# A change to a kernel

A Trainium2 kernel in raw Bass. Each change is traced through the code before it is run; then its result is given, and at the end why.

## The inputs

From the reference program:

~~~python
kernel_name = 'mk_gnn_ffn_d2_gnn_r8_9377a1'
~~~

The reference program's inputs, by name, type and shape:

~~~text
x: float32 [6250, 256]
src: int32 [100000]
dst: int32 [100000]
edge_weight: float32 [100000]
L0_gnn_w_nbr: float32 [256, 256]
L0_gnn_w_own: float32 [256, 256]
L0_gnn_bias: float32 [256]
L0_ffn_Wr: float32 [256, 8]
L0_ffn_br: float32 [8]
L0_ffn_ln_g: float32 [8, 256]
L0_ffn_ln_b: float32 [8, 256]
L0_ffn_W1: float32 [8, 256, 1024]
L0_ffn_b1: float32 [8, 1024]
L0_ffn_W2: float32 [8, 1024, 256]
L0_ffn_b2: float32 [8, 256]
L1_gnn_W: float32 [3, 256, 256]
L1_gnn_b: float32 [3, 256]
L1_gnn_gamma: float32 [3, 256]
L1_gnn_beta: float32 [3, 256]
L1_ffn_W_fx: float32 [256, 512]
L1_ffn_b_fx: float32 [512]
L1_ffn_W_x: float32 [256, 512]
L1_ffn_b_x: float32 [512]
L1_ffn_W_slice: float32 [64, 64]
L1_ffn_b_slice: float32 [64]
L1_ffn_W_q: float32 [64, 64]
L1_ffn_W_k: float32 [64, 64]
L1_ffn_W_v: float32 [64, 64]
L1_ffn_W_out: float32 [512, 256]
L1_ffn_b_out: float32 [256]
L1_ffn_temperature: float32 [1, 8, 1, 1]
~~~

## The kernel

This version passes the check below. Parts that the changes do not touch are left out, as marked.

~~~python
from contextlib import ExitStack
import concourse.bass as bass
from concourse import mybir
P = 128
F32 = mybir.dt.float32
BF16 = mybir.dt.bfloat16
F32R = mybir.dt.float32r
U8 = mybir.dt.uint8
I32 = mybir.dt.int32
U32 = mybir.dt.uint32
ALU = mybir.AluOpType
ACT = mybir.ActivationFunctionType
# ... lines 13 to 22 left out
ET = -(-E // P)
# ... lines 24 to 37 left out
LOADS = 8
AW = D + 1
FAR = 1 << 27
NE = 8
HID = 1024
HJ = HID // P
BR = 2 * P
COLS = (2 * N + NE * (P - 1)) // P
SINGLES = NE + (COLS - NE) % 2
WHOLE = (COLS - SINGLES) // 2
NBLK = WHOLE + SINGLES
SLOTS = COLS * P
FIVE = WHOLE // SINGLES
LAYERS = 3
TPB = 2
LAG = 3
BATCHES = NB - LAG + 1
TAIL = NT - (NB - LAG) * TPB
HEADS = 8
DH = 64
GS = 64
PAIRS = HEADS // 2
PRM = KD + KD + HJ
G = 4
EG = -(-ET // G)
HOTS, LEAD = 8, 6
HEADS_W = HEADS * GS
GB, GP = 8, 2
LOW = P // 4
EP = -(-ET // GP)
RG = 16
MAXDEG = 48
CHAINS = 2
PC = 7
PT = NT // PC
AB, CV = 4, 3
ORDER = (0, 1, 2, 3, 4, 5, 6)
AHEAD_MM = 40
EARLY = (16, 44)
LATE = 56
PLACED = 1
SEEN, SHIFTS, COUNTING = 48, 4, (4, 12, 19, 25)
SLACK = 12
LANES, DOUBTS, ASIDE = 6, 21, 5
SHIFT = 10
class Pass:
    def __init__(self, f, end, late, apart, ahead, lead):
        self.F, self.END, self.LATE = f, end, late
        self.AHEAD, self.LEAD = ahead, lead
        self.TD = 16 * f - 8
        self.GT = ET - self.TD
        self.GG = -(-self.GT // GB)
        self.MM, self.PIECES = f * NT, f * PT
        self.EACH = [landed(self.GT, self.GT, RG, x) for x in range(RG // Q)]
        out = [(t, 2, 16 * (t + 2) + 2 * GB) for t in range(f, NT - 2, 2)]
        taken = [at for _, _, at in out]
        for t in range(0, f, 2):
            n = min(2, f - t)
            at = self.bucket_done(t + n - 1) + late
            while min(abs(at - x) for x in taken) < apart:
                at += 1
            out.append((t, n, at))
            taken.append(at)
        self.GROUPS = sorted(out, key=lambda a: a[2]) + [(NT - 2, 2, ET + 2)]
        self.FIRST = [sum(n for _, n, _ in self.GROUPS[:k]) for k in range(len(self.GROUPS) + 1)]
        ats = [at for _, _, at in self.GROUPS]
        assert min(b - a for a, b in zip(ats, ats[1:])) >= apart
    def quota(self, s):
        if s >= self.END:
            return self.MM
        at = max(s - self.TD - self.LEAD + 1, 0)
        return min(self.MM, self.AHEAD + -(-at * (self.MM - self.AHEAD) // (self.END - self.TD - self.LEAD)))
    def bucket_done(self, i):
        return min(s for s in range(self.TD, ET) if self.quota(s) >= NT * (i + 1))
    def group_of(self, t):
        return next(k for k, (a, n, _) in enumerate(self.GROUPS) if a <= t < a + n)
    def tiles_of(self, h):
        return range(h * GB, min(h * GB + GB, self.GT))
    def rows_of(self, h):
        return -(-len(self.tiles_of(h)) // GP) * LOW
# ... lines 118 to 124 stand in the diff
GGM = -(-GM // GB)
PIECES = WIDE.PIECES
BUCKET = 20
CELLS = P * NT * P
assert CELLS <= 1 << BUCKET
MOVED = 32
LT, TURN = 19, 4
RINGED = {1: FN + 1, 2: FN + 1, 3: FN}
RELOADED = FN + 1
assert LT == FN - TURN and RELOADED % 2 == 0
PARTS = [(c, a, z) for c in ORDER for a, z in ((0, 3), (3, 5), (5, 7))]
def slot(l, t):
    return LT + t % TURN if t < RINGED[l] else t
def earlier(l):
    done = [PASSES[j] for j in range(1, l)]
    return (sum(p.GT for p in done), sum(p.GG for p in done), sum(p.PIECES for p in done), sum(p.F for p in done))
def build(nc, ins, out, dram):
    with ExitStack() as top:
        def sb(name, shape, dt=F32, ctx=top):
            return ctx.enter_context(nc.sbuf_tensor(name, shape, dt))
        def pb(name, ctx, shape=(P, 512), dt=F32):
            return ctx.enter_context(nc.psum_tensor(name, list(shape), dt))
        def sem(name):
            return top.enter_context(nc.semaphore(name))
        def here():
            return -(-nc.sbuf_base // 32) * 32
        c = dict(ident=sb("ident", [P, P]), eps=sb("eps", [P, 1]), valid=sb("valid", [P, NT]), acc_at=here(), ACC=sb("ACC", [P, NT + 1, AW]),
                 mvx=sb("mvx", [P, NT, 2]), rsx=sb("rsx", [P, NT]))
        with ExitStack() as g:
            c.update(
                lane=sb("lane", [P, P], F32, g), x_at=here(), X=sb("X", [P, NT, D], F32, g),
                ones_row=sb("ones_row", [P, NT], F32, g),
                src_at=here(), step_src=sb("step_src", [P, STEPS + R], I32, g), step_dst=sb("step_dst", [P, STEPS + AHEAD], F32, g),
                step_w=sb("step_w", [P, STEPS], F32, g), step_off=sb("step_off", [P, STEPS], I32, g),
                dinv=sb("dinv", [P, NT], F32, g), apart=sb("apart", [P, 1], I32, g),
                mask=sb("mask", [P, 2, EG], F32, g), step_low=sb("step_low", [P, GM], F32, g), target=sb("target", [P, GGM], F32, g),
                mv=sb("mv", [P, NT, 2], F32, g), rs=sb("rs", [P, NT], F32, g),
            )
            c["ring"] = gather_ring(dram["table"], sem)
            c.update(s_clear=sem("a_clear"), s_x2=sem("a_x2"), s_hd=sem("a_hd"),
                     s_moved=[sem(f"a_moved{k}") for k in range(NG)])
            c["moe_at"] = here()
            moe = dict(
                wt=sb("moe_w", [P, 2, NT], F32, g), pos=sb("moe_pos", [P, 2, NT], I32, g), inv=sb("moe_inv", [P, COLS], I32, g),
                put=sb("moe_put", [P, COLS], I32, g),
                expert=sb("moe_expert", [P, NBLK], I32, g), top=sb("moe_top", [P, NT, 2], F32, g),
                idx=sb("moe_idx", [P, NT, 2], U32, g), prm=sb("moe_prm", [P, NE, PRM], F32, g),
            )
            prologue(nc, ins, dram, c, sb, pb, sem)
            c["place_at"] = here()
            d = dict(place=sb("place_d", [P, TD], I32, g), one=sb("one_d", [P, TD], U8, g), s_ed=sem("d_ed"), s_ix=sem("d_ix"),
                     s_acc=[sem(f"d_acc{k}") for k in range(CHAINS)])
            apart = nc.values_load(c["apart"][0:1, 0:1], min_val=0, max_val=1,
                                   skip_runtime_bounds_check_because="it is the minimum of 1 and a count")
            with nc.If(apart > 0):
                general_lists(nc, ins, dram, c, sb, pb)
            first_steps(nc, ins, dram, c, moe, d, sb, pb, sem)
            mixture(nc, ins, dram, c, moe, d, sb, pb, sem)
            convolutions(nc, ins, out, dram, c, moe, d, sb, pb, sem)
def prologue(nc, ins, dram, c, sb, pb, sem):
    with ExitStack() as ctx:
        xn = sb("xn_a", [P, 4 * TG, D], F32, ctx)
        zero = sb("zero_a", [P, D], F32, ctx)
        stat = sb("stat_a", [P, TG, 6], F32, ctx)
        sd = sb("sd_a", [P, NT], F32, ctx)
        src_t = sb("src_t", [P, EC, P], I32, ctx)
        dst_t = sb("dst_t", [P, EC, P], I32, ctx)
        w_t = sb("w_t", [P, EC, P], F32, ctx)
        src_f = sb("src_f", [P, EC, P], F32, ctx)
        dst_f = sb("dst_f", [P, EC, P], F32, ctx)
        dcol = sb("dcol", [P, EC * P], F32, ctx)
        lane_i = sb("lane_i_a", [P, 2, ET], I32, ctx)
        low_i = dst_t[:, :, :].rearrange("p c e -> p (c e)")
        turned_d, turned_s = (t[:, :, :].rearrange("p c e -> p (c e)") for t in (dst_f, src_f))
        pairs, wide = turned_d[:, 0:EP], turned_s[:, 0:EP - 1]
        aside = turned_s[:, EP:EP + TD - TM]
        base = turned_d[:, EP:EP + 2 * GGM].rearrange("p (k g) -> p k g", k=2)
        now_i = sb("now_i", [FL, FW + 2], I32, ctx)
        falls = sb("falls", [FL, FW], F32, ctx)
        deg_i = sb("deg_i", [P, 2, TD], I32, ctx)
# ... lines 205 to 445 left out
    pos_i, number, cnt, tot, off, before, now, stage, pW, pC, dst_i, ones = (t[k] for k in (
        "pos_i", "number", "cnt", "tot", "off", "before", "now", "stage", "pW", "pC", "dst_i", "ones"))
# ... lines 448 to 593 left out
def step_lists(nc, dram, c, sb, pb, own):
# ... lines 595 to 597 left out
    with ExitStack() as ctx:
# ... lines 599 to 694 left out
        def _(pe):
# ... lines 696 to 698 left out
            for k in range(EC):
                pe.wait_ge(s_sel, k + 1)
                for q, lst in enumerate((src_f, dst_f, w_f, tile_f)):
# ... lines 702 to 846 left out
def add_group(c, v, bank, g, off, width):
    acc = c["ACC"][:, :, :].rearrange("p t d -> p (t d)")
    for k, lanes in enumerate((acc[:, 0:NT * AW], acc[:, AW:(NT + 1) * AW])):
# ... lines 850 to 1334 left out
        before = sb("before", [P, P], F32, ctx)
# ... lines 1336 to 1781 left out
def convolutions(nc, ins, out, dram, c, moe, d, sb, pb, sem):
    with ExitStack() as ctx:
# ... lines 1784 to 1823 left out
        with nc.Else():
            with ExitStack() as own:
                b.update(z=sb("z_h", [P, 2, D], F32, own), xin=sb("xin_h", [P, 2, D], F32, own),
                         xt=sb("xt_h", [P, 2, D], F32, own))
                d.update(rows=sb("rows_h", [P, RG, D], F32, own), hot=sb("hot_h", [P, 2 * GB, LOW], F32, own),
                         mid=c["step_off"][:, 256:256 + 2 * D].bitcast(F32).rearrange("p (k d) -> p k d", k=2), spread=place,
                         piece=[nc.alloc_sbuf_tensor_at(f"piece_h{k}", [P, PC, P], U8, offset=at) for k, at in enumerate(
# ... lines 1831 to 1926 left out
def combine(nc, ins, dram, c, moe, d, b, e, q, bank, sb, sem):
    w, vec, xin, xt, pT, pM = b["w"], b["vec"], b["xin"], b["xt"], b["pT"], b["pM"]
    with ExitStack() as ctx:
# ... lines 1930 to 1938 left out
        def _(sp):
# ... lines 1940 to 1948 left out
            for k, name in enumerate(("L1_gnn_b", "L1_gnn_gamma", "L1_gnn_beta")):
# ... lines 1950 to 2079 left out
def fold_sync(sp, ins, e, f):
# ... lines 2081 to 2083 left out
    for n, name in enumerate(("L1_ffn_W_slice", "L1_ffn_W_q", "L1_ffn_W_k", "L1_ffn_W_v")):
# ... lines 2085 to 2195 left out
                    v.scalar_tensor_tensor(out=z[:, u, :], in0=z[:, u, :], scalar=rs[:, u:u + 1], in1=row(2, l),
                                           op0=ALU.mult, op1=ALU.add).then_inc(q["z3"], 1)
            with v.Fori(1, LAYERS) as l:
                steps_vector(nc, c, r, v, b["pS"], D, l)
                v.wait_ge(r["s_add"], (l + 1) * STEPS + OH)
                settle(v)
                with v.Fori(0, NG) as g:
                    v.wait_ge(q["xin"], l * NT + g * TG)
                    epilogue(l - 1, g)
            steps_vector(nc, c, r, v, b["pS"], D, LAYERS)
            v.wait_ge(r["s_add"], (LAYERS + 1) * STEPS + OH)
            v.wait_ge(c["s_x2"], 16 * NG + 16)
            with v.Fori(0, NG) as g:
                epilogue(LAYERS - 1, g)
                v.wait_ge(q["z3"], (LAYERS - 1) * NT + g * TG + TG)
                for u in range(TG):
                    t = g * TG + u
                    v.scalar_tensor_tensor(out=c["ACC"][:, t, 0:D], in0=z[:, u, :], scalar=0.0, in1=c["X"][:, t, :],
                                           op0=ALU.max, op1=ALU.add).then_inc(q["zz"], 1)
                result_moments(v, c, b, q, g * TG, TG)
def layers_hybrid(nc, ins, dram, c, b, d, e, q):
    z, vec, xin, xt, stat, mv, sd, rs = (b[k] for k in ("z", "vec", "xin", "xt", "stat", "mv", "sd", "rs"))
    bank = d["bank"]
    pD = bank[6:8]
    pT, pM = ([bank[k][:, 0:D], bank[k][:, D:2 * D]] for k in (4, 5))
    pL, pU = bank[4], bank[5]
    pS = [bank[k][:, a * D:(a + 1) * D] for k in (1, 3) for a in range(2)]
    r = c["ring"]
    tables = [dram["table"], dram["table1"], dram["table2"]]
    BEFORE = [landed(ET, ET, R, x) for x in range(RG // Q)]
    TAB = 16 * NG
    TILES = len(WIDE.GROUPS)
    assert all(len(p.GROUPS) == TILES for p in PASSES.values())
    PIECED = sum(p.PIECES for p in PASSES.values())
    LAST_OF = NARROW.GROUPS
    FLUSH = ET - 3
    TURNS, LOGITS, WEIGHTS = 12, 14, 29
    BEHIND = {1: 6, 2: 6, LAYERS: 8}
    SOFTMAX, SUMMED, NEXT = 24, 29, 6
    def dinv(t):
        return c["dinv"][:, t:t + 1]
    def sums_bank(l, m):
        return bank[0 if l == LAYERS else m % 2]
    def lanes_bank(l, m):
        return bank[2 if l == LAYERS else 2 + m % 2]
    def landed_before(l, x):
        return BEFORE[x] + sum(PASSES[j].EACH[x] for j in range(1, l))
    def used(l, s):
        return earlier(l)[2] + PASSES[l].quota(s) // PC
    def piece_of(n):
        l = next(j for j in PASSES if n < earlier(j + 1)[2])
        return n - earlier(l)[2]
    def turned_by(s):
        return sum(1 for _, _, at in LAST_OF if at + TURNS < s)
    def weighed_by(s):
        return sum(1 for _, n, at in LAST_OF for u in range(n) if at + WEIGHTS + NEXT * u <= s)
    def un_of(k, u):
        return e["un"][k % 2 * 2 + u]
    def weights_view(a):
        return a.rearrange("(p t) n -> p t n", p=P)
    def group_at(l, t):
        return PASSES[l].GROUPS[PASSES[l].group_of(t)][2]
    def parted():
        out = {}
        for l in range(1, LAYERS):
            p, steps = PASSES[l], []
            for j, g in enumerate(ORDER):
                at = min(s for s in range(p.TD, ET) if p.quota(s) >= p.MM - (PT - 1 - j) * PC) + 2
                ready = max(group_at(l, t) + (16 if t < RELOADED else 13) + BEHIND[l] for t in range(g * PC, g * PC + PC))
                steps.append(max([at, ready] + [x + 3 for x in steps[-1:]]))
            out[l] = [x + k for x in steps for k in range(3)]
        return out
    SPLIT = parted()
    NP = len(PARTS)
    both = d["parts"]
    def part(k):
        g, a, z = PARTS[k]
        return g * PC + a, g * PC + z
    BACK = [k for k in range(NP) if part(k)[0] < RELOADED]
    assert all(part(k)[1] <= RELOADED for k in BACK)
# ... lines 2276 to 2281 stand in the diff
    def nth_back(l, k):
        return (l - 1) * len(BACK) + BACK.index(k)
    FINAL, BACKED = (RAW[x][1] + 16 * len(range(x, LOADED, 3)) for x in (1, 2))
    def part_of(t):
        return next(k for k in range(NP) if part(k)[0] <= t < part(k)[1])
    def stored(l, t):
        return TAB + 16 * (TILES * (l - 1) + PASSES[l].group_of(t) + 1)
    FINALS = [k for k, (t, _, _) in enumerate(LAST_OF) if t < FN]
    def converted(l, s):
        return min(used(l, s - 1 - BEHIND[l]) + CV, PIECED)
    with nc.Block() as block:
        @block.sync
        def _(sp):
            def piece(n):
                i, k = piece_of(n) // PT, ORDER[n % PT]
                if n >= AB:
                    sp.wait_ge(d["s_conv"], n - AB + 1)
                sp.dma_start(d["piece"][n % AB][:, :, :], dense_piece(dram, i, k)).then_inc(d["s_piece"][n % AB], 16)
            def store(l, k):
                t, n, _ = PASSES[l].GROUPS[k]
                table = tables[l].rearrange("(t p) d -> p t d", p=P)
                sp.wait_ge(q["h"], l * NT + PASSES[l].FIRST[k + 1])
                sp.wait_ge(q["tab"], TAB + 16 * (TILES * (l - 1) + k))
                x = slot(l, t)
                sp.dma_start(table[:, t:t + n, :], c["ACC"][:, x:x + n, 0:D]).then_inc(q["tab"], 16)
            def rows_back(l, k):
                a, z = part(k)
                table = tables[l].rearrange("(t p) d -> p t d", p=P)
                sp.wait_ge(d["s_used"], earlier(l + 1)[2] - PT + 1 + k // 3)
                sp.wait_ge(q["tab"], max(stored(l, t) for t in range(a, z)))
                n = nth_back(l, k)
                if n >= 3:
                    sp.wait_ge(*back(n - 3))
                sp.dma_start(both.place(a, z), table[:, a:z, :]).then_inc(back(n)[0], 16)
                if l == LAYERS - 1 and a <= FN < z:
                    sp.wait_ge(*back(LOADED - 4))
                    sp.dma_start(c["ACC"][:, FN, 0:D], table[:, FN, :]).then_inc(back(LOADED - 1)[0], 16)
            def final(k):
                t, n, _ = LAST_OF[k]
                sp.wait_ge(q["zz"], 3 * NARROW.FIRST[k] + n)
                sp.wait_ge(d["s_final"], FINAL + 16 * FINALS.index(k))
                x = slot(LAYERS, t)
                sp.dma_start(dram["x2"].rearrange("(p t) d -> p t d", p=P)[:, t:t + n, :], c["ACC"][:, x:x + n, 0:D]).then_inc(d["s_final"], 16)
            def finals_back():
                sp.wait_ge(d["s_final"], FINAL + 16 * len(FINALS))
                sp.wait_ge(e["s_un"], NARROW.FIRST[FINALS[-1] + 1])
                sp.dma_start(c["ACC"][:, 0:FN, 0:D], dram["x2"].rearrange("(p t) d -> p t d", p=P)[:, 0:FN, :]).then_inc(d["s_back"], 16)
            def residual(k):
                t, n, _ = LAST_OF[k]
                if k >= 2:
                    sp.wait_ge(q["zz"], 3 * NARROW.FIRST[k - 1])
                sp.wait_ge(c["s_x2"], 16 * (NG + k))
                sp.dma_start((xin, xt)[k % 2][:, 0:n, :], dram["x2"].rearrange("(p t) d -> p t d", p=P)[:, t:t + n, :]).then_inc(c["s_x2"], 16)
            def weights(k):
                t, n, _ = LAST_OF[k]
                for u in range(n):
                    o = NARROW.FIRST[k] + u
                    sp.wait_ge(e["s_swt"], o + 1)
                    sp.wait_ge(e["s_kept"], 16 * o)
                    sp.dma_start(weights_view(dram["sw"])[:, t + u, :], e["stage"][o % 2]).then_inc(e["s_kept"], 16)
            loaded = 0
            for l, p in PASSES.items():
                for s in range(p.TD, ET):
                    while loaded < min(used(l, s - 1 - BEHIND[l]) + AB + CV - 1 if s > p.TD else earlier(l)[2] + AB, PIECED):
                        piece(loaded)
                        loaded += 1
                    for k, (t, n, at) in enumerate(p.GROUPS):
                        if l < LAYERS and s == at + 14 + BEHIND[l]:
                            store(l, k)
                        if l == LAYERS and s == at - 12:
                            if k == 0:
                                sp.wait_ge(q["M"], LAYERS * NT + 1)
                            residual(k)
                        if l == LAYERS and s == at + 12 and k in FINALS:
                            final(k)
                        if l == LAYERS and s == at + WEIGHTS + 10:
                            weights(k)
                    for k in BACK:
                        if l < LAYERS and s == SPLIT[l][k]:
                            rows_back(l, k)
                if l < LAYERS:
                    for k, (t, n, at) in enumerate(p.GROUPS):
# ... lines 2364 to 2368 left out
            for k, (_, _, at) in enumerate(LAST_OF):
# ... lines 2370 to 2386 left out
        def _(pe):
# ... lines 2388 to 2454 left out
            def node_turns(k):
                _, n, _ = LAST_OF[k]
                pe.wait_ge(e["s_un"], NARROW.FIRST[k] + n)
# ... lines 2458 to 2464 left out
            def node_logits(k, u):
                o = NARROW.FIRST[k] + u
# ... lines 2467 to 2471 left out
            def node_weights(k, u):
                o = NARROW.FIRST[k] + u
# ... lines 2474 to 2482 left out
            def sliced(s):
                for k, (_, n, at) in enumerate(LAST_OF):
# ... lines 2485 to 2492 left out
            for l, p in PASSES.items():
# ... lines 2494 to 2496 left out
                for i in range(p.GT):
# ... lines 2498 to 2503 left out
                    if l < LAYERS:
                        for k, (_, _, at) in enumerate(p.GROUPS):
# ... lines 2506 to 2512 left out
                if l < LAYERS:
                    for k, (_, _, at) in enumerate(p.GROUPS):
# ... lines 2515 to 2525 left out
        def _(act):
# ... lines 2527 to 2566 left out
            for l in range(1, LAYERS):
                p = PASSES[l]
                for s in range(p.TD, ET + 30):
                    for k, (_, _, at) in enumerate(p.GROUPS):
# ... lines 2571 to 2578 left out
                    for k in range(NP):
                        if s == FIRSTS[l][k]:
                            first_parts(l, k)
                    conversions(converted(l, min(s, ET)))
            def result_root(k):
                t, n, _ = LAST_OF[k]
                act.wait_ge(q["zz"], 3 * NARROW.FIRST[k + 1])
                act.wait_ge(e["s_rsx"], k)
                act.activation(e["sdx"][:, 0:n], c["mvx"][:, t:t + n, 1], ACT.Sqrt, bias=c["eps"][:, 0:1]).then_inc(e["s_sdx"], 1)
            def turned(k):
                _, n, _ = LAST_OF[k]
                act.wait_ge(e["s_T"], k + 1)
                act.activation(e["ut"][:, 0:n, :].rearrange("p u d -> p (u d)"), pU[:, 0:n * D], ACT.Copy).then_inc(e["s_ut"], 1)
            def exponentials(k, u):
                act.wait_ge(e["s_sub"], NARROW.FIRST[k] + u + 1)
                act.activation(e["zs"][:, u, :], e["zs"][:, u, :], ACT.Exp).then_inc(e["s_exp"], 1)
            def turned_weights(k, u):
                o = NARROW.FIRST[k] + u
                act.wait_ge(e["s_W"], o + 1)
                if o >= 2:
                    act.wait_ge(e["s_kept"], 16 * (o - 1))
                act.activation(e["stage"][o % 2], pU[:, :], ACT.Copy).then_inc(e["s_swt"], 1)
            for s in range(NARROW.TD, ET + WEIGHTS + 18):
                for k, (_, n, at) in enumerate(LAST_OF):
                    if s == at + 3:
                        root(LAYERS, k)
                    if s == at + 12:
                        result_root(k)
                    if s == at + TURNS + 8:
                        turned(k)
                    for u in range(n):
                        if s == at + SOFTMAX + 2 + NEXT * u:
                            exponentials(k, u)
                        if s == at + WEIGHTS + 8 + NEXT * u:
                            turned_weights(k, u)
                conversions(converted(LAYERS, min(s, ET)))
        @block.vector
        def _(v):
            def row(k, l):
                return vec[:, k, l - 1, :]
            def hots(l, h):
                tiles = PASSES[l].tiles_of(h)
                n, x = len(tiles), PASSES[l].TD - TM + tiles[0]
                v.tensor_tensor(d["hot"][:, h % 2 * GB:h % 2 * GB + n, :],
                                c["lane"][:, 0:LOW].rearrange("p (o l) -> p o l", o=1).to_broadcast([P, n, LOW]),
                                c["step_low"][:, x:x + n].rearrange("p (t o) -> p t o", o=1).to_broadcast([P, n, LOW]),
                                ALU.is_equal).then_inc(r["s_hot"], n)
            def kept(l, h):
                p = PASSES[l]
                m, k, x = earlier(l)[1] + h, p.rows_of(h), (p.TD - TM) // GB + h
                v.wait_ge(r["s_mm"], ET + m + 1)
                v.tensor_scalar(d["spread"][:, m % 2, :], c["lane"][:, :], c["target"][:, x:x + 1], None, ALU.is_equal)
                v.tensor_copy(d["mid"][0:k, m % 2, :], sums_bank(l, m)[0:k, 0:D]).then_inc(d["s_mid"], 1)
            offs, rested = {}, [0]
            def added(l, h):
                m, g = earlier(l)[1] + h, PASSES[l].TD // G + GB // G * h
                if h % 4 == 0:
                    loaded = bucket_offsets(nc, c, g, min(LOADS, EG - g))
                    offs.update({h + k: loaded[GB // G * k] for k in range(4) if GB // G * k < len(loaded)})
                v.wait_ge(d["s_spread"], m + 1)
                v.wait_ge(r["s_add"], 2 * (EG + m))
                if rested[0]:
                    v.wait_ge(d["s_third"], rested[0])
                if l == LAYERS and h == 0:
                    v.wait_ge(*back(LOADED - 1))
                add_group(c, v, lanes_bank(l, m), g, offs[h], D)
            def dense_sum(l, i):
                o = earlier(l)[3] + i
                v.wait_ge(d["s_used"], PT * (o + 1))
                if i < RINGED[l]:
                    if i < TURN:
                        v.wait_ge(q["tab"], TAB + 16 * TILES * (l - 1))
                    elif l < LAYERS:
                        v.wait_ge(q["tab"], stored(l, i - TURN))
                    else:
                        v.wait_ge(d["s_final"], FINAL + 16 * (FINALS.index(NARROW.group_of(i - TURN)) + 1))
                    v.tensor_reduce(c["ACC"][:, slot(l, i), 0:D], pD[o % 2][:, :].rearrange("p (k d) -> p d k", k=2), AX.X, ALU.add).then_inc(d["s_sum"], 2)
                else:
                    v.tensor_tensor(c["ACC"][:, i, 0:D], pD[o % 2][:, D:2 * D], c["ACC"][:, i, 0:D], ALU.add).then_inc(d["s_sum"], 1)
                    v.wait_ge(d["s_sum"], 2 * o + 1)
                    v.tensor_tensor(c["ACC"][:, i, 0:D], pD[o % 2][:, 0:D], c["ACC"][:, i, 0:D], ALU.add).then_inc(d["s_sum"], 1)
            def second_parts(l, k):
                a, z = part(k)
                if l == 0:
                    v.wait_ge(c["s_hd"], PARTS[k][0] + 1)
                else:
                    v.wait_ge(d["s_first"], 1 + (l - 1) * NP + k + 1)
                rows = both.place(a, z) if l > 0 and k in BACK else c["ACC"][:, a:z, 0:D]
                v.tensor_tensor(both.seconds(a, z), rows, both.firsts(a, z).bitcast(F32), ALU.subtract).then_inc(d["s_third"], 1)
# ... lines 2668 to 2676 stand in the diff
                t, n, at = p.GROUPS[k]
                v.wait_ge(r["s_add"], 2 * (EG + earlier(l)[1] + (p.GG if at >= ET else (at - p.TD) // GB - 1)))
                if t < p.F:
                    v.wait_ge(d["s_sum"], 2 * (earlier(l)[3] + t + n))
                if l < LAYERS:
                    v.wait_ge(q["xin"], l * NT + p.FIRST[k])
                for u in range(n):
                    v.scalar_tensor_tensor(out=z[:, u, :], in0=c["ACC"][:, slot(l, t + u), 0:D], scalar=dinv(t + u),
                                           in1=row(0, l), op0=ALU.mult, op1=ALU.add).then_inc(q["z"], 1)
            def stats(l, k):
                _, n, _ = PASSES[l].GROUPS[k]
                v.wait_ge(q["z"], (l - 1) * NT + PASSES[l].FIRST[k] + n)
                if l == LAYERS and k > 0:
                    v.wait_ge(q["zz"], 3 * PASSES[l].FIRST[k])
                for u in range(n):
                    v.bn_stats(stat[:, u, :], z[:, u, :]).then_inc(q["stat"], 1)
            def aggregates(l, k):
                _, n, _ = PASSES[l].GROUPS[k]
                v.wait_ge(q["stat"], l * NT + PASSES[l].FIRST[k] + n)
                for u in range(n):
                    v.bn_aggr(mv[:, u, :], stat[:, u, :]).then_inc(q["mv"], 1)
            def deviations(l, k):
                _, n, _ = PASSES[l].GROUPS[k]
                v.wait_ge(q["sd"], NG + (l - 1) * TILES + k + 1)
                v.reciprocal(rs[:, 0:n], sd[:, 0:n]).then_inc(q["rs"], 1)
            def gains(l, k):
                _, n, _ = PASSES[l].GROUPS[k]
                for u in range(n):
                    v.scalar_tensor_tensor(out=z[:, u, :], in0=z[:, u, :], scalar=mv[:, u, 0:1], in1=row(1, l),
                                           op0=ALU.subtract, op1=ALU.mult).then_inc(q["z2"], 1)
            def shifts(l, k):
                _, n, _ = PASSES[l].GROUPS[k]
                v.wait_ge(q["rs"], NG + (l - 1) * TILES + k + 1)
                v.wait_ge(q["z2"], (l - 1) * NT + PASSES[l].FIRST[k] + n)
                for u in range(n):
                    v.scalar_tensor_tensor(out=z[:, u, :], in0=z[:, u, :], scalar=rs[:, u:u + 1], in1=row(2, l),
                                           op0=ALU.mult, op1=ALU.add).then_inc(q["z3"], 1)
            def results(l, k):
                t, n, _ = PASSES[l].GROUPS[k]
                v.wait_ge(q["z3"], (l - 1) * NT + PASSES[l].FIRST[k] + n)
                v.wait_ge(c["s_x2"], 16 * (NG + k + 1))
                for u in range(n):
                    v.scalar_tensor_tensor(out=c["ACC"][:, slot(l, t + u), 0:D], in0=z[:, u, :], scalar=0.0, in1=(xin, xt)[k % 2][:, u, :],
                                           op0=ALU.max, op1=ALU.add).then_inc(q["zz"], 1)
            def result_stats(l, k):
                t, n, _ = PASSES[l].GROUPS[k]
                v.wait_ge(q["zz"], PASSES[l].FIRST[k] * 3 + n)
                for u in range(n):
                    v.bn_stats(stat[:, u, :], c["ACC"][:, slot(l, t + u), 0:D]).then_inc(q["zz"], 1)
            def result_moments(l, k):
                t, n, _ = PASSES[l].GROUPS[k]
                v.wait_ge(q["zz"], PASSES[l].FIRST[k] * 3 + 2 * n)
                for u in range(n):
                    v.bn_aggr(c["mvx"][:, t + u, :], stat[:, u, :]).then_inc(q["zz"], 1)
            def nodes(l, k, u):
                if u == 0:
                    sums(l, k)
                elif u == 1:
                    stats(l, k)
                elif u == 2:
                    aggregates(l, k)
                elif u == 5:
                    deviations(l, k)
                elif u == 6:
                    gains(l, k)
                elif u == 7:
                    shifts(l, k)
                elif u == 9 and l == LAYERS:
                    results(l, k)
                elif u == 10 and l == LAYERS:
                    result_stats(l, k)
                elif u == 11 and l == LAYERS:
                    result_moments(l, k)
                elif u == 13 and l == LAYERS:
                    result_deviations(k)
                elif u == 14 and l == LAYERS:
                    normalised(k)
                elif l == LAYERS:
                    for x in range(PASSES[l].GROUPS[k][1]):
                        softmax(k, x, u - NEXT * x)
# ... lines 2757 to 2760 left out
            def normalised(k):
                t, n, _ = LAST_OF[k]
                v.wait_ge(e["s_rsx"], k + 1)
                if k >= 2:
                    v.wait_ge(e["s_S"], NARROW.FIRST[k - 1] + 1)
# ... lines 2766 to 2768 left out
            def softmax(k, x, u):
                o, t = NARROW.FIRST[k] + x, LAST_OF[k][0] + x
# ... lines 2771 to 2789 left out
                elif u == SUMMED + 2:
                    v.wait_ge(e["s_inv"], o + (2 if t == NT - 1 else 1))
                    v.wait_ge(e["s_S"], NARROW.FIRST[k] + 1)
# ... lines 2793 to 2797 left out
            for l, p in PASSES.items():
# ... lines 2799 to 2803 left out
                for i in range(p.GT + 2):
# ... lines 2805 to 2815 left out
                    for k, (_, _, at) in enumerate(p.GROUPS):
# ... lines 2817 to 2823 left out
                for s in range(ET + 2, ET + 2 + (28 if l < LAYERS else SUMMED + 10)):
                    for k, (_, _, at) in enumerate(p.GROUPS):
# ... lines 2826 to 3084 left out
def project(nc, out, dram, c, e, bank, s_kept, sem):
# ... lines 3086 to 3088 left out
    with nc.Block() as block:
# ... lines 3090 to 3105 left out
        def _(pe):
            for k, (first, end) in enumerate(SPANS):
# ... lines 3108 to 3150 left out
~~~

## The check

Each version is built for the chip and then run in the instruction-level simulator with its race detector on. The run must end, and the outputs must be finite and agree with the reference within bounds. A version can fail by a data race, a semaphore race, a deadlock, NaN or inf, wrong values, a read of memory that it has not written, or a refusal by the build. The simulator fills memory that was never written with NaN and refuses most reads of bytes that still belong to an earlier tile.

## Change 1, to the kernel above

~~~diff
--- before.py
+++ after.py
@@ -118,7 +118,7 @@
 def landed(k, tiles, ring, x):
     return sum(1 for i in range(min(tiles, k // Q * Q + Q)) if i % ring // Q == x)
 WIDE, NARROW = Pass(27, 752, 7, 10, AHEAD_MM, 0), Pass(23, 728, 10, 14, AHEAD_MM, 0)
-PASSES = {1: Pass(27, 752, 7, 10, 0, 9), 2: WIDE, 3: NARROW}
+PASSES = {1: Pass(27, 752, 7, 10, 0, 5), 2: WIDE, 3: NARROW}
 F, TD, FN, TM = WIDE.F, WIDE.TD, NARROW.F, NARROW.TD
 ED = TD * P
 GM = ET - TM
@@ -2276,6 +2276,7 @@
     FIRSTS = {l: [max(x + (3 if n in BACK else 0) - n for n, x in enumerate(SPLIT[l][:k + 1])) + k for k in range(NP)] for l in SPLIT}
     LOADED = 2 * len(BACK) + 1
     RAW = [(d["s_raw"], 0), (d["s_final"], MOVED), (d["s_back"], 3 * 16)]
+    SECONDS = {l: [x + 1 if x < ET - 20 else max(x + 1, ET + 10 + k) for k, x in enumerate(FIRSTS[l])] for l in FIRSTS}
     def back(n):
         s, base = RAW[n % 3]
         return s, base + 16 * (n // 3 + 1)
@@ -2668,9 +2669,9 @@
                 rested[0] = l * NP + k + 1
             def parts(l, s):
                 for k in range(NP):
-                    if l == 1 and s == PASSES[l].TD + k:
+                    if l == 1 and s == PASSES[l].TD + k // 2:
                         second_parts(0, k)
-                    if l < LAYERS and s == FIRSTS[l][k] + 1:
+                    if l < LAYERS and s == SECONDS[l][k]:
                         second_parts(l, k)
             def sums(l, k):
                 p = PASSES[l]
~~~

### Trace

1. Hunks in order.
 - `PASSES[1]`: LEAD goes from 9 to 5, which alters `quota`, `bucket_done`, GROUPS and `used` for layer 1.
 - New table `SECONDS`, built from `FIRSTS` and `ET`; it is host-side Python with no operands.
 - `parts`: `second_parts(0, k)` moves from step TD+k to TD+k//2. `second_parts(l, k)` moves from `FIRSTS[l][k] + 1` to `SECONDS[l][k]`. This touches the VectorE order, `both.seconds`, `s_third` and `rested`.

2. Sizes. Pass 1 has F=27, so `TD = 16*27-8` = 424. FN = 23, since `LT == FN - TURN` gives 19 = 23-4; RELOADED = 24. ORDER has 7 entries with PC = 7, and `PT = NT // PC`, so NT = 49 and PT = 7. PARTS holds 7*3 entries, so NP = 21 and k runs 0..20.

3. Does the new LEAD break the Pass constructor? MM = 27*49 = 1323. The ramp begins at s = 424+5 = 429 and spans 752-424-5 = 323 steps, about 4.1 matmuls a step. Early groups shift slightly, and the `while min(abs(at - x) ...) < apart` loop moves each new one clear of those already taken. The last appended group sits at ET+2, and END stays 752, so the late buckets barely move. No fault here.

4. Does the earlier ramp want layer 0's parts before VectorE issues them? Part k covers about 7/3 tiles, so its first matmul comes near step 428+0.57k. Its second part is issued at 424+k//2, which is at 434 for k=20, against about 439. The two-per-step change therefore keeps ahead. Each call still waits `c["s_hd"]`, and `.then_inc(d["s_third"], 1)` still follows in k order.

5. When are layer 1's late parts scheduled? In `parted`, the last j=6 has g=6, tiles 42..48. The group of tiles 47 and 48 is `(NT - 2, 2, ET + 2)`. Those tiles are not below RELOADED, so `ready` = ET+2+13+BEHIND[1] = ET+2+13+6 = ET+21. The other two terms are no larger in effect: quota reaches MM at about 752, and the previous step+3 follows groups no later than about 768. SPLIT[1][18..20] = ET+21, ET+22, ET+23.

6. FIRSTS for k=20: the term at n=18 is ET+21-18 = ET+3, and plus 20 this gives ET+23. Parts in BACK have their tiles in g of 3 or less and come earlier. So FIRSTS[1][20] is ET+23, inside ScalarE's `range(p.TD, ET + 30)`. Formerly VectorE took it at ET+24.

7. SECONDS for the same k: x = ET+23 is not below ET-20, so the value is max(ET+24, ET+10+20) = ET+30. For k=19 it is max(ET+23, ET+29) = ET+29. Does the VectorE program reach both? The main loop `for i in range(p.GT + 2)` covers TD..ET+1. The tail is `for s in range(ET + 2, ET + 2 + (28 if l < LAYERS else SUMMED + 10))`. For l=1 this is range(ET+2, ET+30), whose last s is ET+29. Part 19 is met exactly; part 20 at ET+30 is not. The `parts` calls themselves are in left-out lines, but these ranges join at ET+2 in units of s, and the tests are equalities.

8. What follows from the missed call? After layer 0 `s_third` has had 21 increments, and after layer 1 only 20 more, making 41. ScalarE's `first_parts(1, 20)` still runs. In layer 2 the first `second_parts(2, 0)` sets `rested[0] = l * NP + k + 1` = 2*21+0+1 = 43, while its own increment brings the count to 42. The next `added` holds `v.wait_ge(d["s_third"], rested[0])` = 43, so VectorE waits for an increment that only a later VectorE instruction could give. VectorE's queue is strict FIFO, as the Trainium skill's TensorE page states, so it never passes. TensorE's waits on the parts are left out.

9. Layer 2 loses its own part 20 likewise: BEHIND[2] is 6 as well, so the same arithmetic gives ET+30. Could moving calls later instead overwrite anything first? The delayed calls stay in increasing k, and `d["s_first"]` is still waited on before each read, so ordering of those reads holds.

10. Weighing. The omission is decided when the instruction lists are built, so it holds on every schedule. Data could be stale only if TensorE proceeded without the missing part; the `s_third` count itself stops VectorE in layer 2. The forecast is a hang, with the remaining doubt being an offset in the unprinted call of `parts`.

Verdict before the run: it deadlocks (chance of passing: 9 in 100).

### Result

The version deadlocked.

~~~text
DeadlockException: Deadlock detected!
simulate(): machine quiescent with 6 timeline(s) still parked — deadlock:
  Core 0: PE waits for DVE, DVE waits for PE.
  The program has branches, so an instruction said to be still to come may never run.
  Core 0: PE is stuck at I-38326 (EventSemaphore, just before kernel.py:2423): h_third (Sem241) is 41 and must be >= 42. DVE I-49799 (TensorTensor, kernel.py:2668) would add 1, but comes 677 instructions after I-48385, where DVE is stuck; 19 more instructions would add to it.
  Core 0: DVE is stuck at I-48385 (EventSemaphore, just before kernel.py:2656): h_used (Sem243) is 195 and must be >= 196. PE I-38333 (Matmult, kernel.py:2423) would add 1, but comes 7 instructions after I-38326, where PE is stuck; 343 more instructions would add to it.
  Core 0: ACT is stuck at I-44877 (Activation, kernel.py:2564): h_used (Sem243) is 195 and must be >= 196. PE I-38333 (Matmult, kernel.py:2423) would add 1, but comes 7 instructions after I-38326, where PE is stuck; 343 more instructions would add to it.
  Core 0: SP is stuck at I-31011 (DMACopy, kernel.py:2300): h_conv (Sem240) is 198 and must be >= 199. ACT I-44877 (Activation, kernel.py:2564) would add 1, but ACT is stuck at it; 340 more instructions would add to it.
  Core 0: PL is stuck at I-33265 (RegisterMove, just before kernel.py:2384): s_mm (Sem111) is 828 and must be >= 829. PE I-38374 (Matmult, kernel.py:2439) would add 1, but comes 42 instructions after I-38326, where PE is stuck; 96 more instructions would add to it.
~~~

## Trying a fix

Step 7 found it: `SECONDS[1][20]` is ET+30, past the tail's last s, ET+29. Hence h_third stops at 21+20 = 41, below PE's 42. DVE stands in layer 2's first `dense_sum`, h_used 195 of 189+7 = 196, before the `rested` wait. Layer 2 has the same slip.

~~~diff
--- before.py
+++ after.py
@@ -2277,5 +2277,5 @@
     LOADED = 2 * len(BACK) + 1
     RAW = [(d["s_raw"], 0), (d["s_final"], MOVED), (d["s_back"], 3 * 16)]
-    SECONDS = {l: [x + 1 if x < ET - 20 else max(x + 1, ET + 10 + k) for k, x in enumerate(FIRSTS[l])] for l in FIRSTS}
+    SECONDS = {l: [x + 1 if x < ET - 20 else max(x + 1, ET + 9 + k) for k, x in enumerate(FIRSTS[l])] for l in FIRSTS}
     def back(n):
         s, base = RAW[n % 3]
~~~

Part 20 now falls at ET+29, the last step of the tail, and part 19 at ET+28, in both layers, so each layer adds its 21 counts to `s_third`. The late parts stay in order and after their first parts. No loop grows. The remaining risk is a wait or buffer reuse in left-out lines that the delayed parts, or the earlier ramp of layer 1, upset only after the old stopping point. Chance of passing: 85 in 100.

The patched version passed the check.

The run confirms that the missing call was the fault, and no second fault shows; the patched version was not run on a chip. The patch cures it and keeps the change, giving up one step of delay wherever the `ET + 10 + k` term was the larger. The tail loop was another place: with 29 in place of 28 for `l < LAYERS` its last step would be ET+30 and `SECONDS` could stay as it was; that was not run, and the lines in the body of that loop that call `parts` are left out.

## Why change 1 failed

The rule comes from the code: `parts` emits a call only where the step equals the table's entry, so every entry must fall inside the range of the loop that makes the test; an entry past its end drops the call silently, with the increment that others wait for. Before the change the call came at `FIRSTS[l][k] + 1` = ET+24, inside the loop. The two waits are in the program itself, so a chip would hang too (not run).

The trace in hindsight. Steps 5 to 7 decided it, and the count of 41 in step 8 holds.

Step 8 is false in its waiter: "the next `added` holds ... = 43, so VectorE waits". VectorE stops earlier, in layer 2's first `dense_sum`; TensorE is the one stopped on `s_third`. Step 10's "the `s_third` count itself stops VectorE in layer 2" is false likewise.

Step 7 took the unprinted call of `parts` to run over the printed ranges; the runs bear that out. Step 9's loss of layer 2's part 20 fits the message: one plus 19 further increments is 20, not 21. The patched version does not have it.

To carry over. When a change moves calls that are emitted by an equality test on a step number, compute the smallest and the largest step in the new table and check that both lie inside the range of the loop that makes the test.
